# A change to a kernel

A Trainium2 kernel in raw Bass. Each change is traced through the code before it is run; then its result is given, and at the end why.

## The inputs

From the reference program:

~~~python
kernel_name = 'mk_vit_tower_d4_tok_img1024_r4_005dec'
~~~

The reference program's inputs, by name, type and shape:

~~~text
x: float32 [4, 512, 256, 4]
L0_tok_weight: float32 [256, 4]
L0_tok_weighted_sum: float32 [256, 256]
L0_attn_Wq: float32 [256, 256]
L0_attn_bq: float32 [256]
L0_attn_Wk: float32 [256, 256]
L0_attn_bk: float32 [256]
L0_attn_Wv: float32 [256, 256]
L0_attn_bv: float32 [256]
L0_attn_Wo: float32 [256, 256]
L0_attn_bo: float32 [256]
L0_attn_Wks: float32 [256]
L0_attn_bks: float32 []
L0_ffn_w_gate: float32 [768, 256]
L0_ffn_w_up: float32 [768, 256]
L0_ffn_w_down: float32 [256, 768]
L1_attn_wq: float32 [256, 256]
L1_attn_bq: float32 [256]
L1_attn_wk: float32 [256, 256]
L1_attn_bk: float32 [256]
L1_attn_wv: float32 [256, 256]
L1_attn_bv: float32 [256]
L1_attn_wo: float32 [256, 256]
L1_attn_bo: float32 [256]
L1_attn_gamma: float32 [256]
L1_attn_beta: float32 [256]
L1_attn_pe: float32 [1, 1250, 256]
L1_ffn_sim_matrix: float32 [256, 16]
L1_ffn_gates: float32 [16]
L1_ffn_q_proj: float32 [16, 256, 64]
L1_ffn_k_proj: float32 [16, 256, 64]
L1_ffn_v_proj: float32 [16, 256, 64]
L1_ffn_o_proj: float32 [16, 64, 256]
L2_attn_W_spin: float32 [256, 256]
L2_attn_b_spin: float32 [256]
L2_attn_W_global: float32 [256, 256]
L2_attn_W_J: float32 [256, 256]
L2_attn_beta: float32 [1]
L2_ffn_w_gate: float32 [704, 256]
L2_ffn_w_up: float32 [704, 256]
L2_ffn_w_down: float32 [256, 704]
L3_attn_qkv_w: float32 [256, 768]
L3_attn_qkv_b: float32 [768]
L3_attn_out_w: float32 [256, 256]
L3_attn_out_b: float32 [256]
L3_attn_g_attn: float32 [256]
L3_attn_b_attn: float32 [256]
L3_attn_g1: float32 [256]
L3_attn_b1: float32 [256]
L3_attn_g2: float32 [256]
L3_attn_b2: float32 [256]
L3_attn_w_ctx: float32 [256, 256]
L3_attn_w_x: float32 [256, 256]
L3_attn_b_inl: float32 [256]
L3_attn_ff_w1: float32 [256, 1024]
L3_attn_ff_b1: float32 [1024]
L3_attn_ff_w2: float32 [1024, 256]
L3_attn_ff_b2: float32 [256]
L3_ffn_attn_mask: bool [1024, 1024]
L3_ffn_Wg: float32 [256, 16]
L3_ffn_Wq: float32 [16, 256, 64]
L3_ffn_bq: float32 [16, 64]
L3_ffn_Wkv: float32 [16, 256, 128]
L3_ffn_bkv: float32 [16, 128]
L3_ffn_Wo: float32 [16, 64, 256]
L3_ffn_bo: float32 [256]
L3_ffn_ln_g: float32 [256]
L3_ffn_ln_b: float32 [256]
~~~

## The kernel

This version passes the check below. Parts that the changes do not touch are left out, as marked.

~~~python
from contextlib import ExitStack, contextmanager
import numpy as np
import concourse.bass as bass
import concourse.mybir as mybir
F32 = mybir.dt.float32
BF16 = mybir.dt.bfloat16
U32 = mybir.dt.uint32
ALU = mybir.AluOpType
ACT = mybir.ActivationFunctionType
AX = mybir.AxisListType
ds = bass.ds
P = 128
B, T, C = 4, 512, 256
N = B * T
NT = N // P
CT = C // P
TPB = T // P
# ... lines 18 to 29 left out
    def load(self, eng, dst, name, sem, pattern=None, **sizes):
        src = self.dram[name]
# ... lines 32 to 41 left out
def stage(k, name, sems, buffers=(), psum=()):
# ... lines 43 to 48 left out
        s.ps = ctx.enter_context(nc.psum_tensor(f"{name}_ps", [P, 8, 512], F32))
        s.block = ctx.enter_context(nc.Block())
# ... lines 51 to 54 left out
def clear_retired(k, pool):
    for x in k.to_clear:
        pool.sem_clear(x)
# ... lines 58 to 71 left out
    def link(self, ins):
        self.mark(ins)
        self.settle()
def copy_rows(ap, n):
    return ap.rearrange("p (a b) -> p a b", b=n)
# ... lines 77 to 83 left out
        ch = Chain(pool, s["c_pool"])
# ... lines 85 to 118 left out
        ch = Chain(dve, s["c_dve"])
# ... lines 120 to 144 left out
        xs, xsem = [s["x0b"], s["x1b"]], [s["x0"], s["x1"]]
# ... lines 146 to 162 left out
        def _(pool):
            clear_retired(k, pool)
            pool.wait_ge(s["w"], 32)
            nc.gpsimd.partition_broadcast(s["wd"][:, :], s["wd"][0:1, :], P).then_inc(s["wb"], 1)
            pool.wait_ge(s["wb"], 1)
            maker.gpsimd(pool)
# ... lines 169 to 207 left out
def attention(k, c, name, h, src, pre, w, out_mode, mask, x=None, ctx_out=None):
    nc = k.nc
    with ExitStack() as ctx:
        def sb(n, cols, dt=F32):
            return ctx.enter_context(nc.sbuf_tensor(f"{name}_{n}", [P, cols], dt))
# ... lines 213 to 216 left out
        scratch = nc.dram_tensor(f"{name}_scratch", [B, 3, 2, C, T], BF16, kind="Internal").ap()
# ... lines 218 to 225 left out
    G4 = TPB * C
# ... lines 227 to 232 left out
        xn = [s["xnb"][:, i * G4:(i + 1) * G4] for i in range(2)]
        xf = [s["xfb"][:, i * CT * T:(i + 1) * CT * T] for i in range(2)]
        part = [[t_[:, i * 4 * T:(i + 1) * 4 * T] for t_ in (s["hib"], s["midb"], s["lob"])] for i in range(2)]
        V_BANKS = (4, 5, 7)
        @s.block.gpsimd
        def _(pool):
            clear_retired(k, pool)
            if x is not None and pre == "pe":
                for b in range(B):
                    pool.wait_ge(s["xn"], b + 1)
                    nc.gpsimd.tensor_copy(x[:, b * G4:(b + 1) * G4], xn[b % 2]).then_inc(s["pool"], 1)
# ... lines 244 to 282 left out
                nc.vector.tensor_tensor(s["rb"][:, :], s["qfb"][:, :], part[b % 2][0], ALU.subtract
                                        ).then_inc(s["r"], 1)
# ... lines 285 to 294 left out
                nc.vector.tensor_tensor(part[b % 2][2], s["rb"][:, :], part[b % 2][1], ALU.subtract
                                        ).then_inc(s["lo"], 1)
# ... lines 297 to 361 left out
                for n, sem in ((0, s["hi"]), (1, s["mid"]), (2, s["lo"])):
# ... lines 363 to 375 left out
        def _(pool):
            clear_retired(k, pool)
# ... lines 378 to 434 left out
        def _(act):
            for b in range(B):
                for kt in range(TPB):
                    n = b * TPB + kt
                    act.wait_ge(s["mt"], n + 1)
                    nc.scalar.copy(maskt[:, n * T + kt * P:(n + 1) * T], bank(b, kt)[:, kt * P:]).then_inc(s["md"], 1)
def attention_core(k, c, name, scratch, v, att, mask, maskb, maskt):
# ... lines 442 to 450 left out
    with stage(k, name, sems, bufs) as s:
        G = GH * T
# ... lines 453 to 460 left out
        ld = [s["ld0"], s["ld1"], s["ld2"], s["ld3"]]
# ... lines 462 to 464 left out
        def run(eng, body, ch=None):
# ... lines 466 to 620 left out
            def spread_rows(x):
                dve.wait_ge(s["mc"], x.n + 1)
                nc.vector.tensor_copy(copy_rows(qs[x.g][96:P, :], T),
                                      mrow[x.par][96:P, None, :].to_broadcast([32, GH, T])).then_inc(s["rp"], 1)
# ... lines 625 to 705 left out
        def _(pool):
            clear_retired(k, pool)
            for t in range(NT):
                cols = slice(t * C, (t + 1) * C)
                y = ctx_out[:, cols] if out_mode == "ctx" else s["yb_"][:, t % 2 * C:(t % 2 + 1) * C]
                pool.wait_ge(s["yb"], t + 1)
                nc.gpsimd.tensor_tensor(res[:, cols], res[:, cols], y, ALU.add).then_inc(s["yd"], 1)
# ... lines 713 to 733 left out
        def _(act):
            for t in range(NT):
                act.wait_ge(s["tr"], t + 1)
                if t >= 4:
                    act.wait_ge(s["y"], t - 3)
                nc.scalar.copy(af[t % 4], s.ps[:, t % 4, 0:C]).then_inc(s["af"], 1)
        @s.block.vector
        def _(dve):
            for t in range(NT):
                y = ctx_out[:, t * C:(t + 1) * C] if out_mode == "ctx" else s["yb_"][:, t % 2 * C:(t % 2 + 1) * C]
                dve.wait_ge(s["y"], t + 1)
                if t >= 2 and out_mode != "ctx":
                    dve.wait_ge(s["yd"], t - 1)
                nc.vector.tensor_tensor(y, s.ps[:, 4 + t % 4, 0:C], w.bo[:, :], ALU.add).then_inc(s["yb"], 1)
def norm_tiles(k, dve, ch, s, src, dst, b, n):
    nc = k.nc
    G4 = TPB * C
    for j in range(TPB):
        last = nc.vector.bn_stats(s["stt"][:, j * 6:j * 6 + 6], src[:, ds(b * G4 + j * C, C)])
    ch.link(last)
    for j in range(TPB):
        last = nc.vector.bn_aggr(s["mv"][:, 2 * j:2 * j + 2], s["stt"][:, j * 6:j * 6 + 6])
# ... lines 756 to 759 left out
        last = nc.vector.tensor_scalar(dst[:, ds(b * G4 + j * C, C)], src[:, ds(b * G4 + j * C, C)],
                                       s["mv"][:, 2 * j:2 * j + 1], s["rsv"][:, j:j + 1], ALU.subtract, ALU.mult)
# ... lines 762 to 768 left out
    def _(pool):
        clear_retired(k, pool)
        pool.wait_ge(s["m"], 1)
        k.nc.gpsimd.partition_all_reduce(out, s["m1"][:, :], P, bass.bass_isa.ReduceOp.max).then_inc(s["all"], 1)
# ... lines 773 to 789 left out
def quantised_buffers(k, ctx, name):
    w = Weights()
    w.gate, w.up, w.down = (ctx.enter_context(k.nc.sbuf_tensor(f"{name}_{n}", [P, FT * C], F32))
# ... lines 793 to 796 left out
    W = FT * C
    @staticmethod
    def buffers(kind):
        W = WeightQuantiser.W
# ... lines 801 to 803 left out
        self.k, self.c, self.s, self.name, self.w, self.kind, self.bank = k, c, s, name, w, kind, bank
        self.chain = None
    def load(self, sp):
        W, s = self.W, self.s
# ... lines 808 to 811 left out
        nc, s, kind, W = self.k.nc, self.s, self.kind, self.W
        blk = 32 if kind == "int4" else 16
        NB = W // blk
        ch = self.chain = self.chain or Chain(dve, s["q_dve"])
# ... lines 816 to 838 left out
        nc, s, W = self.k.nc, self.s, self.W
# ... lines 840 to 860 left out
def quantised_ffn(k, c, h, w):
    nc = k.nc
    with ExitStack() as ctx:
        def sb(n, cols, dt=F32):
            return ctx.enter_context(nc.sbuf_tensor(f"f0_{n}", [P, cols], dt))
# ... lines 866 to 878 left out
        def integers(ch, out, v, r, top=QMAX):
# ... lines 880 to 885 left out
            def _(pool):
                clear_retired(k, pool)
                pool.wait_ge(s["m"], 1)
                nc.gpsimd.partition_all_reduce(col["maxx"], s["m1"][:, :], P, bass.bass_isa.ReduceOp.max).then_inc(s["all"], 1)
            @s.block.vector
            def _(dve):
                ch = Chain(dve, s["dve"])
                for b in range(B):
                    norm_tiles(k, dve, ch, s, h, x, b, b)
                    ch.link(nc.vector.tensor_reduce(s["mx"][:, ds(b, 1)], x[:, ds(b * TPB * C, TPB * C)], AX.X, ALU.max,
                                                    apply_absolute_value=True))
                nc.vector.tensor_reduce(s["m1"][:, :], s["mx"][:, :], AX.X, ALU.max).then_inc(s["m"], 1)
            @s.block.scalar
            def _(act):
                for b in range(B):
                    norm_sd(k, c, act, s, b)
        with ExitStack() as big:
            G = big.enter_context(nc.sbuf_tensor("f0_G", [P, FT * N], F32))
            U = big.enter_context(nc.sbuf_tensor("f0_U", [P, FT * N], F32))
            GB = TPB * C
            with stage(k, "f0u", ["dve", "xi", "tr", "xf", "gu", "ev", "seen", "m", "all"],
# ... lines 907 to 910 left out
                def _(pool):
                    clear_retired(k, pool)
                    pool.wait_ge(s["m"], 2)
                    for i, m in enumerate(("maxg", "maxu")):
                        nc.gpsimd.partition_all_reduce(col[m], s["m1"][:, i:i + 1], P,
                                                       bass.bass_isa.ReduceOp.max).then_inc(s["all"], 1)
# ... lines 917 to 940 left out
                def _(act):
                    for b in range(B):
# ... lines 943 to 946 left out
                        for m in range(2 * FT):
                            n = 2 * FT * b + m
                            act.wait_ge(s["gu"], n + 1)
                            dst = (G, U)[m % 2]
# ... lines 951 to 1050 left out
            with stage(k, "f0d", ["dve", "sc", "r", "o", "y", "yd"], [("ob", 2 * FT * T, F32)]) as s:
                ob = [s["ob"][:, i * FT * T:(i + 1) * FT * T] for i in range(2)]
                @s.block.gpsimd
                def _(pool):
                    clear_retired(k, pool)
# ... lines 1056 to 1082 left out
                def _(pe):
                    for b in range(B):
                        pe.wait_ge(s["o"], b + 1)
                        for j in range(TPB):
                            t = b * TPB + j
                            if t >= 4:
                                pe.wait_ge(s["yd"], t - 3)
# ... lines 1090 to 1094 left out
G4 = TPB * C
def fetch(k, sp, sem, items):
    for buf, inp, pattern, sizes in items:
        k.load(sp, buf, inp, sem, pattern, **sizes)
def spread_rows(k, pool, loaded, items, rows, sem):
    pool.wait_ge(loaded, 16 * len(items))
    for buf in rows:
        k.nc.gpsimd.partition_broadcast(buf, buf[0:1, :], P).then_inc(sem, 1)
STATS = [("stt", NT * 6, F32), ("mv", NT * 2, F32), ("sdv", NT, F32), ("rsv", NT, F32)]
def all_stats(k, dve, ch, s, src):
    nc = k.nc
    for t in range(NT):
        last = nc.vector.bn_stats(s["stt"][:, t * 6:(t + 1) * 6], src[:, t * C:(t + 1) * C])
    ch.link(last)
    for t in range(NT):
        last = nc.vector.bn_aggr(s["mv"][:, 2 * t:2 * t + 2], s["stt"][:, t * 6:t * 6 + 6])
    last.then_inc(s["var"], 1)
    dve.wait_ge(s["var"], 1)
    dve.wait_ge(s["sd"], 1)
    ch.link(nc.vector.reciprocal(s["rsv"][:, :], s["sdv"][:, :]))
def all_sd(k, c, act, s):
# ... lines 1116 to 1133 stand in the diff
               [("stt", TPB * 6, F32), ("mv", TPB * 2, F32), ("sdv", TPB, F32), ("rsv", TPB, F32)]) as s:
        if items:
            @s.block.sync
            def _(sp):
                fetch(k, sp, s["ld"], items)
                sp.wait_ge(s["ld"], 16 * len(items))
        @s.block.gpsimd
        def _(pool):
            clear_retired(k, pool)
            if items:
                spread_rows(k, pool, s["ld"], items, rows, s["b"])
            if gamma is not None:
                if rows:
                    pool.wait_ge(s["b"], len(rows))
                for b in range(B):
                    pool.wait_ge(s["gd"], b + 1)
                    dv = copy_rows(dst[:, b * G4:(b + 1) * G4], C)
                    nc.gpsimd.tensor_tensor(dv, dv, beta[:, None, :].to_broadcast([P, TPB, C]), ALU.add
                                            ).then_inc(s["bd"], 1)
        @s.block.vector
        def _(dve):
            ch = Chain(dve, s["dve"])
            def add(b):
                dve.wait_ge(s["bd"], b + 1)
                a = add_to[:, b * G4:(b + 1) * G4]
                nc.vector.tensor_tensor(a, a, dst[:, b * G4:(b + 1) * G4], ALU.add).then_inc(s["done"], 1)
            for b in range(B):
                norm_tiles(k, dve, ch, s, src, dst, b, b)
                if gamma is not None:
                    if b == 0 and rows:
                        dve.wait_ge(s["b"], len(rows))
                    dv = copy_rows(dst[:, b * G4:(b + 1) * G4], C)
# ... lines 1166 to 1172 left out
        def _(act):
            for b in range(B):
                norm_sd(k, c, act, s, b)
def pe_turn(k, c, ps, src, sem, width=C):
# ... lines 1177 to 1183 left out
def act_turn(k, act, ps, dst, wait, n, done):
    for a in range(2):
        act.wait_ge(wait, 2 * n + a + 1)
        k.nc.scalar.copy(copy_rows(dst, T)[:, :, a * 256:(a + 1) * 256], copy_rows(ps[:, a, :], 256)).then_inc(done, 1)
KP_ = ("(a p) n -> p a n", {"p": P})
def mixture(k, c, h):
    nc = k.nc
    E, HD = 16, 64
    with ExitStack() as ctx:
        def sb(n, cols, dt=F32):
            return ctx.enter_context(nc.sbuf_tensor(f"m_{n}", [P, cols], dt))
# ... lines 1195 to 1197 left out
        norm_all(k, c, "m_n", h, x,
                 items=[(copy_rows(wq[:, :], 3 * E * HD), "m_wqkv", *KP_), (copy_rows(wo[:, :], C), "m_wo", *KP_),
                        (copy_rows(sim[:, :], E), "m_sim", *KP_), (gates[0:1, :], "m_gates", None, {})],
                 rows=[gates[:, :]])
# ... lines 1202 to 1221 left out
            def _(pe):
                pe.wait_ge(s["sq"], 1)
                for i in range(CT):
                    mm = nc.tensor.matmul(s.ps[:, 0, 0:E], c.ones[:, :], s["sqb"][:, i * E:(i + 1) * E], start=i == 0,
                                          stop=i == CT - 1)
                mm.then_inc(s["nps"], 1)
            @s.block.scalar
            def _(act):
                nc.scalar.activation(gates[:, :], gates[:, :], ACT.Sigmoid).then_inc(s["sg"], 1)
                act.wait_ge(s["nps"], 1)
                nc.scalar.activation(s["rn"][:, :], s.ps[:, 0, 0:E], ACT.Sqrt).then_inc(s["sd"], 1)
# ... lines 1233 to 1243 left out
        def _(pool):
            clear_retired(k, pool)
            with pool.Fori(0, B) as b:
                pool.wait_ge(s["pj0"], b + 1)
                nc.gpsimd.tensor_copy(s["xsb"][:, :], x[:, ds(b * G4, G4)]).then_inc(s["xs"], 1)
# ... lines 1249 to 1257 left out
                        mm = nc.tensor.matmul(s.ps[:, 0, j * E:(j + 1) * E], s["xfb"][:, i * T + j * P:i * T + (j + 1) * P],
                                              sim[:, i * E:(i + 1) * E], start=i == 0, stop=i == CT - 1)
# ... lines 1260 to 1348 left out
        def _(pool):
            clear_retired(k, pool)
            with pool.Fori(0, B) as b:
                pool.wait_ge(s["tr"], b + 1)
                nc.gpsimd.tensor_copy(copy_rows(s["qsb"][:, :], 2 * HD),
                                      qkv[:, ds(b * TPB * 3 * HD, TPB * 3 * HD)].rearrange("p (t n) -> p t n", n=3 * HD)
                                      [:, :, 0:2 * HD]).then_inc(s["qs"], 1)
        @s.block.tensor
        def _(pe):
            pe.sem_inc(s["tr"], 1)
            pe.sem_inc(s["yd"], 1)
# ... lines 1360 to 1465 left out
def spin_attention(k, c, h, w2):
    nc = k.nc
    with ExitStack() as ctx:
        def sb(n, cols, dt=F32):
            return ctx.enter_context(nc.sbuf_tensor(f"p_{n}", [P, cols], dt))
        x, wsp, wj, wg, bc, br, beta = (sb("x", NT * C), sb("wsp", CT * C), sb("wj", CT * C), sb("wg", CT * C),
                                        sb("bc", CT), sb("br", C), sb("beta", 1))
        items = [(copy_rows(wsp[:, :], C), "p_wspin", *KP_), (copy_rows(wj[:, :], C), "p_wj", *KP_),
                 (copy_rows(wg[:, :], C), "p_wg", *KP_), (bc[:, :], "p_bcol", None, {}),
                 (br[0:1, :], "p_brow", None, {}), (beta[0:1, :], "p_beta", None, {})]
        rows = [br[:, :], beta[:, :]]
        S, E = sb("S", CT * N), sb("E", CT * N)
        st = sb("st", NT * C)
        W = CT * T
# ... lines 1480 to 1488 left out
            def _(pool):
                clear_retired(k, pool)
                spread_rows(k, pool, s["ld"], items, rows, s["b"])
            @s.block.sync
            def _(sp):
                fetch(k, sp, s["ld"], items)
                quantiser.load(sp)
# ... lines 1496 to 1611 left out
            def _(pool):
                clear_retired(k, pool)
                pool.sem_inc(s["sc"], NB)
                with pool.Fori(0, B // 2) as i:
                    for u in range(2):
                        pool.wait_ge(s["sc"], i * NB + NB)
                        nc.gpsimd.tensor_copy(es[u], E[:, ds(i * (2 * W) + u * W, W)]).then_inc(s["es"], 1)
# ... lines 1619 to 1684 left out
                        nc.vector.tensor_tensor(a, a, tho[j % 2], ALU.add).then_inc(s["yd"], 1)
# ... lines 1686 to 1700 left out
def fp4_ffn(k, c, h, w):
    nc = k.nc
    NP = NT // 2
    I = 704
    HI = I // 2
    XB, HB_ = 2 * C // 16, 2 * I // 16
    with ExitStack() as ctx:
        def sb(n, cols, dt=F32):
            return ctx.enter_context(nc.sbuf_tensor(f"f2_{n}", [P, cols], dt))
        x = sb("x", NT * C)
        norm_all(k, c, "f2_n", h, x)
        with stage(k, "f2a", ["dve", "dvex", "xq", "tr", "xf", "gu", "si", "mu", "hq", "ht", "hf", "y", "yd"],
# ... lines 1713 to 1719 left out
            def _(pool):
                clear_retired(k, pool)
# ... lines 1722 to 1780 left out
                    nc.vector.tensor_tensor(d, d, s.ps[:, 7, :], ALU.add).then_inc(s["yd"], 1)
# ... lines 1782 to 1826 left out
            def _(pe):
# ... lines 1828 to 1850 left out
                def down(i, u):
# ... lines 1852 to 1860 left out
                    if u == 0 and i:
                        pe.wait_ge(s["yd"], i)
# ... lines 1863 to 1881 left out
                        turn_x(i + 2)
STEPS, DT = 8, 0.1
def inertial_attention(k, c, h):
    nc = k.nc
    H4 = 1024
    HT = H4 // P
    with ExitStack() as ctx:
# ... lines 1889 to 2049 stand in the diff
                nc.gpsimd.tensor_tensor(d, d, x[:, b * G4:(b + 1) * G4], ALU.add).then_inc(s["hx"], 1)
        @s.block.tensor
        def _(pe):
            def down(b):
                pe.wait_ge(s["hd"], HT * (b + 1))
                for j in range(TPB):
                    n = TPB * b + j
                    if n >= 2:
                        pe.wait_ge(s["yd"], n - 1)
                    out = s.ps[:, 6 + n % 2, 0:C]
                    for i in range(HT):
                        mm = nc.tensor.matmul(out, hid[b % 2][:, i * T + j * P:i * T + (j + 1) * P],
# ... lines 2062 to 2071 stand in the diff
                for m in range(HT):
                    n = HT * b + m
                    if n >= 4:
                        pe.wait_ge(s["hd"], n - 3)
                    for i in range(CT):
                        mm = nc.tensor.matmul(s.ps[:, 2 + n % 4, :], w1[:, i * H4 + m * P:i * H4 + (m + 1) * P],
                                              xf[b % 2][:, i * T:(i + 1) * T], start=i == 0, stop=i == CT - 1)
                    mm.then_inc(s["hp"], 1)
                if b + 1 < B:
                    turn(b + 1)
                if b:
                    down(b - 1)
            down(B - 1)
        @s.block.scalar
# ... lines 2086 to 2092 stand in the diff
                    if b >= 2 and m == 0:
                        act.wait_ge(s["y"], TPB * (b - 1))
                    nc.scalar.activation(hid[b % 2][:, m * T:(m + 1) * T], s.ps[:, 2 + n % 4, :], ACT.Gelu,
                                         bias=b1[:, m:m + 1]).then_inc(s["hd"], 1)
        @s.block.vector
        def _(dve):
# ... lines 2099 to 2107 stand in the diff
                for j in range(TPB):
                    n = TPB * b + j
                    dve.wait_ge(s["y"], n + 1)
                    d = h[:, n * C:(n + 1) * C]
                    nc.vector.tensor_tensor(d, d, s.ps[:, 6 + n % 2, 0:C], ALU.add).then_inc(s["yd"], 1)
def last_norm(k, c, h, out):
    nc = k.nc
    with ExitStack() as ctx:
        x, g, b = (ctx.enter_context(nc.sbuf_tensor(f"l_{n}", [P, m], F32)) for n, m in
                   (("x", NT * C), ("g", C), ("b", C)))
        items = [(g[0:1, :], "l_g", None, {}), (b[0:1, :], "l_b", None, {})]
        with stage(k, "l_n", ["dve", "var", "sd", "g", "be", "added", "stored", "ld", "b"],
                   [("stt", NT * 6, F32), ("mv", NT * 2, F32), ("sdv", NT, F32), ("rsv", NT, F32), ("rs2", NT, F32),
                    ("v2", NT, F32)]) as s:
            mv = s["mv"][:, :].rearrange("p (t s) -> p t s", s=2)
            @s.block.vector
            def _(dve):
# ... lines 2125 to 2130 left out
                last.then_inc(s["var"], 1)
                dve.wait_ge(s["var"], 1)
                dve.wait_ge(s["sd"], 1)
                ch.link(nc.vector.reciprocal(s["rsv"][:, :], s["sdv"][:, :]))
                ch.link(nc.vector.tensor_tensor(s["v2"][:, :], mv[:, :, 1], s["rsv"][:, :], ALU.mult))
                nc.vector.tensor_tensor(s["v2"][:, :], s["v2"][:, :], s["rsv"][:, :], ALU.mult).then_inc(s["var"], 1)
                dve.wait_ge(s["sd"], 2)
                ch.link(nc.vector.reciprocal(s["rs2"][:, :], s["sdv"][:, :]))
                ch.link(nc.vector.tensor_tensor(s["rsv"][:, :], s["rsv"][:, :], s["rs2"][:, :], ALU.mult))
# ... lines 2140 to 2142 left out
                    nc.vector.tensor_tensor(hq, hq, x[:, q * G4:(q + 1) * G4], ALU.add).then_inc(s["added"], 1)
# ... lines 2144 to 2157 left out
            def _(act):
                act.wait_ge(s["var"], 1)
                nc.scalar.activation(s["sdv"][:, :], mv[:, :, 1], ACT.Sqrt, bias=c.eps[:, 0:1]).then_inc(s["sd"], 1)
                act.wait_ge(s["var"], 2)
                nc.scalar.activation(s["sdv"][:, :], s["v2"][:, :], ACT.Sqrt, bias=c.eps[:, 0:1]).then_inc(s["sd"], 1)
# ... lines 2163 to 2180 left out
def attention_weights(k, ctx, name, sparse=False, pre=None):
    nc = k.nc
    w = Weights()
    def sb(n, cols):
        return ctx.enter_context(nc.sbuf_tensor(f"{name}_{n}", [P, cols], F32))
    w.wqk, w.wv, w.wo = sb("wqk", CT * 2 * C), sb("wv", CT * C), sb("wo", CT * C)
# ... lines 2187 to 2192 left out
        w.gamma, w.beta = sb("gamma", C), sb("beta", C)
    w.loaded = nc.alloc_semaphore(f"{name}_loaded")
# ... lines 2195 to 2225 left out
        def _(dve):
            dve.wait_ge(w.loaded, w.loads)
            nc.vector.tensor_scalar(w.bqk[:, 0:2], w.bqk[:, 0:2], 0.25, None, ALU.mult).then_inc(s["q"], 1)
            if sparse:
                for i in range(CT):
                    nc.vector.tensor_copy(w.wks[:, i * P:(i + 1) * P],
                                          w.wksc[:, i:i + 1].to_broadcast([P, P])).then_inc(s["b"], 1)
    return w
def build(nc, dram, out):
    k = Core(nc, dram)
    with ExitStack() as top:
        def sb(n, cols, dt=F32):
            return top.enter_context(nc.sbuf_tensor(n, [P, cols], dt))
        c = Constants()
        c.ident, c.ones, c.eps = sb("ident", P), sb("ones", P), sb("eps", 1)
        c.magic, c.minus_magic = sb("magic", 1), sb("minus_magic", 1)
        c.identb, c.fold, c.tri, c.onesb, c.lnm, c.lnlo, c.causal = (
            sb(n, P, BF16) for n in ("identb", "fold", "tri", "onesb", "lnm", "lnlo", "causal"))
        c.before, c.future = (sb(n, TPB * T, BF16) for n in ("before", "future"))
# ... lines 2245 to 2252 left out
        with ExitStack() as ctx:
            w = attention_weights(k, ctx, "a1", pre="pe")
            x = ctx.enter_context(nc.sbuf_tensor("a1_x", [P, NT * C], F32))
            gamma, beta = (ctx.enter_context(nc.sbuf_tensor(f"a1_{n}", [P, C], F32)) for n in ("gamma", "beta"))
            attention(k, c, "a1", h, h, "pe", w, "x", None, x=x)
            norm_all(k, c, "a1_n", x, x, gamma, beta, add_to=h, items=[
                (gamma[0:1, :], "a1_gamma", None, {}), (beta[0:1, :], "a1_beta", None, {})],
                rows=[gamma[:, :], beta[:, :]])
        mixture(k, c, h)
        with ExitStack() as layer2:
            w2 = quantised_buffers(k, layer2, "f2")
# ... lines 2264 to 2267 left out
def kernel(**inputs):
# ... lines 2269 to 2273 left out
    lay = {
# ... lines 2275 to 2278 left out
    def column(*vs):
        return _np.concatenate([v.reshape(-1, P).T for v in vs], 1)
# ... lines 2281 to 2297 left out
    lay["p_wspin"], lay["p_wj"], lay["p_wg"] = (g[f"L2_attn_{n}"].T for n in ("W_spin", "W_J", "W_global"))
    lay["p_bcol"], lay["p_brow"] = column(g["L2_attn_b_spin"]), g["L2_attn_b_spin"][None]
    lay["p_beta"] = g["L2_attn_beta"][None]
    a = "L2_ffn_w_"
    lay["f2_gate"], lay["f2_up"] = (_np.pad(g[a + n], ((0, FF - 704), (0, 0))) for n in ("gate", "up"))
    lay["f2_down"] = _np.pad(g[a + "down"], ((0, 0), (0, FF - 704)))
    a = "L3_attn_"
    lay["a3_wqk"], lay["a3_wv"] = g[a + "qkv_w"][:, :2 * C], g[a + "qkv_w"][:, 2 * C:]
    lay["a3_bqk"], lay["a3_bv"] = column(g[a + "qkv_b"][:2 * C]), g[a + "qkv_b"][None, 2 * C:]
    lay["a3_wo"], lay["a3_bo"] = g[a + "out_w"], g[a + "out_b"][None]
# ... lines 2308 to 2315 stand in the diff
    dram = {n: nc.dram_tensor(f"in_{n}", v.shape, _mybir.dt.float32, kind="ExternalInput").ap()
            for n, v in lay.items()}
    out = nc.dram_tensor("result", (B, T, C), _mybir.dt.float32, kind="ExternalOutput").ap()
    build(nc, dram, out)
    r = _run(nc, [{f"in_{n}": v for n, v in lay.items()}], core_ids=[0])
    return r.results[0]["result"]
~~~

## The check

Each version is built for the chip and then run in the instruction-level simulator with its race detector on. The run must end, and the outputs must be finite and agree with the reference within bounds. A version can fail by a data race, a semaphore race, a deadlock, NaN or inf, wrong values, a read of memory that it has not written, or a refusal by the build. The simulator fills memory that was never written with NaN and refuses most reads of bytes that still belong to an earlier tile.

## Change 1, to the kernel above

~~~diff
--- before.py
+++ after.py
@@ -1116,18 +1116,6 @@
     act.wait_ge(s["var"], 1)
     k.nc.scalar.activation(s["sdv"][:, :], s["mv"][:, :].rearrange("p (t s) -> p t s", s=2)[:, :, 1], ACT.Sqrt,
                            bias=c.eps[:, 0:1]).then_inc(s["sd"], 1)
-def scaled_norm(k, ch, s, src, dst, gamma, b):
-    nc = k.nc
-    for t in range(b * TPB, (b + 1) * TPB):
-        last = nc.vector.tensor_scalar(dst[:, t * C:(t + 1) * C], src[:, t * C:(t + 1) * C],
-                                       s["mv"][:, 2 * t:2 * t + 1], s["rsv"][:, t:t + 1], ALU.subtract, ALU.mult)
-    ch.link(last)
-    dv = copy_rows(dst[:, b * G4:(b + 1) * G4], C)
-    nc.vector.tensor_tensor(dv, dv, gamma[:, None, :].to_broadcast([P, TPB, C]), ALU.mult).then_inc(s["gd"], 1)
-def add_beta(k, pool, s, dst, beta, b):
-    pool.wait_ge(s["gd"], b + 1)
-    dv = copy_rows(dst[:, b * G4:(b + 1) * G4], C)
-    k.nc.gpsimd.tensor_tensor(dv, dv, beta[:, None, :].to_broadcast([P, TPB, C]), ALU.add).then_inc(s["bd"], 1)
 def norm_all(k, c, name, src, dst, gamma=None, beta=None, add_to=None, items=(), rows=()):
     nc = k.nc
     with stage(k, name, ["dve", "var", "sd", "gd", "bd", "done", "ld", "b"],
@@ -1889,161 +1877,214 @@
         def sb(n, cols, dt=F32):
             return ctx.enter_context(nc.sbuf_tensor(f"i_{n}", [P, cols], dt))
         x, cx = sb("x", NT * C), sb("cx", NT * C)
-        norm_all(k, c, "i_n", h, x)
+        wc, wx, w1, w2 = sb("wc", CT * C), sb("wx", CT * C), sb("w1", CT * H4), sb("w2", HT * C)
+        bi, b1, b2, gb1, gb2 = sb("bi", CT), sb("b1", HT), sb("b2", C), sb("gb1", 2 * CT), sb("gb2", 2 * CT)
+        items = [(b2[0:1, :], "i_b2", None, {}), (gb1[:, :], "i_gb1", None, {}), (gb2[:, :], "i_gb2", None, {}),
+                 (copy_rows(wc[:, :], C), "i_wctx", *KP_), (copy_rows(wx[:, :], C), "i_wx", *KP_),
+                 (copy_rows(w1[:, :], H4), "i_w1", *KP_), (copy_rows(w2[:, :], C), "i_w2", *KP_),
+                 (bi[:, :], "i_binl", None, {}), (b1[:, :], "i_b1", None, {})]
+        norm_all(k, c, "i_n", h, x, items=items, rows=[b2[:, :]])
         with ExitStack() as inner:
             w = attention_weights(k, inner, "a3", pre="affine")
             attention(k, c, "a3", h, x, "affine", w, "ctx", "causal", x=x, ctx_out=cx)
-        wc, wx, w1, w2 = sb("wc", CT * C), sb("wx", CT * C), sb("w1", CT * H4), sb("w2", HT * C)
-        bi, b1, b2, g1, be1, g2, be2 = (sb("bi", CT), sb("b1", HT), sb("b2", C), sb("g1", C), sb("be1", C),
-                                        sb("g2", C), sb("be2", C))
-        items = [(g1[0:1, :], "i_g1", None, {}), (be1[0:1, :], "i_be1", None, {}),
-                 (g2[0:1, :], "i_g2", None, {}), (be2[0:1, :], "i_be2", None, {}), (b2[0:1, :], "i_b2", None, {}),
-                 (copy_rows(wc[:, :], C), "i_wctx", *KP_), (copy_rows(wx[:, :], C), "i_wx", *KP_),
-                 (copy_rows(w1[:, :], H4), "i_w1", *KP_), (copy_rows(w2[:, :], C), "i_w2", *KP_),
-                 (bi[:, :], "i_binl", None, {}), (b1[:, :], "i_b1", None, {})]
         xs = sb("xs", NT * C)
-        rows = [g1[:, :], be1[:, :], g2[:, :], be2[:, :], b2[:, :]]
-        with ExitStack() as inner:
-            xf, cf, z = (inner.enter_context(nc.sbuf_tensor(f"i_{n}", [P, CT * N], F32)) for n in ("xf", "cf", "z"))
-            with stage(k, "i_t", ["ld", "b", "dve", "var", "sd", "gd", "bd", "z", "tr", "xf", "trc", "cf", "cp", "cd"],
-                       [("cfb", 2 * CT * T, F32)] + STATS) as s:
-                ctxf = [s["cfb"][:, i * CT * T:(i + 1) * CT * T] for i in range(2)]
-                @s.block.sync
-                def _(sp):
-                    fetch(k, sp, s["ld"], items)
-                @s.block.gpsimd
-                def _(pool):
-                    clear_retired(k, pool)
-                    nc.gpsimd.memset(z[:, :], 0.0).then_inc(s["z"], 1)
-                    spread_rows(k, pool, s["ld"], items, rows, s["b"])
-                    pool.wait_ge(s["b"], len(rows))
-                    for b in range(B):
-                        add_beta(k, pool, s, xs, be1, b)
-                @s.block.tensor
-                def _(pe):
-                    for b in range(B):
-                        pe_turn(k, c, s.ps[:, 2:4, :], cx[:, b * G4:(b + 1) * G4], s["trc"])
-                        pe.wait_ge(s["cf"], 2 * b + 2)
-                        if b == 0:
-                            pe.wait_ge(s["ld"], 16 * len(items))
-                        for m in range(CT):
-                            if b >= 2:
-                                pe.wait_ge(s["cd"], 2 * b - 3 + m)
-                            for i in range(CT):
-                                mm = nc.tensor.matmul(s.ps[:, 4 + (2 * b + m) % 4, :],
-                                                      wc[:, i * C + m * P:i * C + (m + 1) * P],
-                                                      ctxf[b % 2][:, i * T:(i + 1) * T], start=i == 0, stop=i == CT - 1)
-                            mm.then_inc(s["cp"], 1)
-                        if b:
-                            pe.wait_ge(s["xf"], 2 * b)
-                        pe.wait_ge(s["bd"], b + 1)
-                        pe_turn(k, c, s.ps, xs[:, b * G4:(b + 1) * G4], s["tr"])
-                @s.block.scalar
-                def _(act):
-                    all_sd(k, c, act, s)
-                    for b in range(B):
-                        act_turn(k, act, s.ps[:, 2:4, :], ctxf[b % 2], s["trc"], b, s["cf"])
-                        for m in range(CT):
-                            act.wait_ge(s["cp"], 2 * b + m + 1)
-                            nc.scalar.activation(cf[:, m * N + b * T:m * N + (b + 1) * T],
-                                                 s.ps[:, 4 + (2 * b + m) % 4, :], ACT.Identity,
-                                                 bias=bi[:, m:m + 1]).then_inc(s["cd"], 1)
-                @s.block.vector
-                def _(dve):
-                    ch = Chain(dve, s["dve"])
-                    all_stats(k, dve, ch, s, x)
-                    dve.wait_ge(s["b"], len(rows))
-                    scaled_norm(k, ch, s, x, xs, g1, 0)
-                    for b in range(B):
-                        if b + 1 < B:
-                            scaled_norm(k, ch, s, x, xs, g1, b + 1)
-                        for a in range(2):
-                            dve.wait_ge(s["tr"], 2 * b + a + 1)
-                            nc.vector.tensor_copy(copy_rows(xf[:, :], N)[:, :, b * T + a * 256:b * T + (a + 1) * 256],
-                                                  copy_rows(s.ps[:, a, :], 256)).then_inc(s["xf"], 1)
-            with stage(k, "i_s", ["mm", "arg", "u", "d", "z", "xs"], [("arg0", B * CT * T, F32), ("d0", B * CT * T, F32)]) as s:
-                def chunk(v, b):
-                    return copy_rows(v[:, :], N)[:, :, b * T:(b + 1) * T]
-                def slot(v, b):
-                    return copy_rows(v[:, b * CT * T:(b + 1) * CT * T], T)
-                @s.block.tensor
-                def _(pe):
-                    pe.sem_inc(s["mm"], 1)
-                    with pe.Fori(0, STEPS) as i:
-                        for b in range(B):
-                            pe.wait_ge(s["xs"], 4 * i + b + 1)
-                            for m in range(CT):
-                                for f in range(CT):
-                                    mm = nc.tensor.matmul(s.ps[:, 2 * b + m, :], wx[:, f * C + m * P:f * C + (m + 1) * P],
-                                                          xf[:, f * N + b * T:f * N + (b + 1) * T], start=f == 0,
-                                                          stop=f == CT - 1)
-                            mm.then_inc(s["mm"], 1)
-                @s.block.vector
-                def _(dve):
-                    dve.sem_inc(s["xs"], B)
-                    def finish(n, b):
-                        dve.wait_ge(s["d"], n)
-                        nc.vector.scalar_tensor_tensor(chunk(z, b), chunk(z, b), 1.0 - DT, slot(s["d0"], b), ALU.mult,
-                                                       ALU.add).then_inc(s["z"], 1)
-                        dve.wait_ge(s["z"], n)
-                        nc.vector.scalar_tensor_tensor(chunk(xf, b), chunk(z, b), DT * DT, chunk(xf, b), ALU.mult,
-                                                       ALU.add).then_inc(s["xs"], 1)
-                    with dve.Fori(0, STEPS) as i:
-                        for b in range(B):
-                            dve.wait_ge(s["mm"], 4 * i + b + 2)
-                            nc.vector.tensor_tensor(slot(s["arg0"], b), s.ps[:, 2 * b:2 * b + 2, :], chunk(cf, b),
-                                                    ALU.add).then_inc(s["arg"], 1)
-                            if b:
-                                finish(4 * i + b, b - 1)
-                        finish(4 * i + B, B - 1)
-                @s.block.scalar
-                def _(act):
-                    with act.Fori(0, STEPS) as i:
-                        for b in range(B):
-                            act.wait_ge(s["arg"], 4 * i + b + 1)
-                            nc.scalar.activation(slot(s["arg0"], b), slot(s["arg0"], b), ACT.Tanh).then_inc(s["u"], 1)
-                @s.block.gpsimd
-                def _(pool):
-                    clear_retired(k, pool)
-                    with pool.Fori(0, STEPS) as i:
-                        for b in range(B):
-                            pool.wait_ge(s["u"], 4 * i + b + 1)
-                            nc.gpsimd.tensor_tensor(slot(s["d0"], b), slot(s["arg0"], b), chunk(xf, b),
-                                                    ALU.subtract).then_inc(s["d"], 1)
-            with stage(k, "i_b", ["tr", "x"]) as s:
-                @s.block.gpsimd
-                def _(pool):
-                    clear_retired(k, pool)
-                @s.block.tensor
-                def _(pe):
-                    for n in range(NT // 2):
-                        if n >= 4:
-                            pe.wait_ge(s["x"], n - 3)
-                        for u in range(2):
-                            for i in range(CT):
-                                last = nc.tensor.transpose(s.ps[:, n % 4, u * C + i * P:u * C + (i + 1) * P],
-                                                           xf[:, i * N + (2 * n + u) * P:i * N + (2 * n + u + 1) * P],
-                                                           c.ident[:, :])
-                        last.then_inc(s["tr"], 1)
-                @s.block.vector
-                def _(dve):
-                    for n in range(NT // 2):
-                        dve.wait_ge(s["tr"], n + 1)
-                        d = x[:, n * 2 * C:(n + 1) * 2 * C]
-                        nc.vector.tensor_tensor(d, d, s.ps[:, n % 4, :], ALU.add).then_inc(s["x"], 1)
-        gelu_ffn(k, c, h, x, xs, g2, be2, w1, b1, w2, b2, HT)
-def gelu_ffn(k, c, h, x, xs, g2, be2, w1, b1, w2, b2, HT):
+        inertial_steps(k, c, x, cx, xs, wc, wx, bi, gb1)
+        gelu_ffn(k, c, h, x, xs, gb2, w1, b1, w2, b2, HT)
+def turn_chunk(k, c, bank, src, i):
+    for j in range(TPB):
+        last = k.nc.tensor.transpose(bank[:, j * P:(j + 1) * P], src[:, j * C + i * P:j * C + (i + 1) * P],
+                                     c.ident[:, :])
+    return last
+def plain_norm(k, ch, s, src, dst, b):
+    for t in range(b * TPB, (b + 1) * TPB):
+        last = k.nc.vector.tensor_scalar(dst[:, t * C:(t + 1) * C], src[:, t * C:(t + 1) * C],
+                                         s["mv"][:, 2 * t:2 * t + 1], s["rsv"][:, t:t + 1], ALU.subtract, ALU.mult)
+    return last
+def inertial_steps(k, c, x, cx, xs, wc, wx, bi, gb1):
+    nc = k.nc
+    W = CT * T
+    with stage(k, "i_s", ["dve", "var", "sd", "nd", "trc", "ctx", "cp", "cf", "hi", "rest", "mid", "parts", "trx", "xf",
+                          "mm", "arg", "u", "z", "xn", "w", "back", "added"],
+               [("xfb", B * W, F32), ("ub", B * W, F32), ("zb", B * W, F32), ("cfb", B * W, F32),
+                ("hib", B * T, BF16), ("midb", B * T, BF16), ("lob", B * T, BF16), ("rb", B * T, F32)] + STATS) as s:
+        xf, u, z, cf, wv = ([t_[:, b * W:(b + 1) * W] for b in range(B)]
+                            for t_ in (s["xfb"], s["ub"], s["zb"], s["cfb"], xs))
+        hi, mid, lo, rest = ([t_[:, b * T:(b + 1) * T] for b in range(B)]
+                             for t_ in (s["hib"], s["midb"], s["lob"], s["rb"]))
+        @s.block.gpsimd
+        def _(pool):
+            clear_retired(k, pool)
+            for b in range(B):
+                pool.wait_ge(s["hi"], b + 1)
+                nc.gpsimd.tensor_tensor(rest[b], cf[b][:, T:W], hi[b], ALU.subtract).then_inc(s["rest"], 1)
+            for b in range(B):
+                pool.wait_ge(s["mid"], b + 1)
+                nc.gpsimd.tensor_tensor(lo[b], rest[b], mid[b], ALU.subtract).then_inc(s["parts"], 1)
+        @s.block.tensor
+        def _(pe):
+            def turn_context(b):
+                for i in range(CT):
+                    if b:
+                        pe.wait_ge(s["ctx"], 2 * (b - 1) + i + 1)
+                    turn_chunk(k, c, s.ps[:, 4 + i, :], cx[:, b * G4:(b + 1) * G4], i).then_inc(s["trc"], 1)
+            def turn_state(b):
+                pe.wait_ge(s["nd"], b + 1)
+                for i in range(CT):
+                    if b:
+                        pe.wait_ge(s["xf"], 2 * (b - 1) + i + 1)
+                    turn_chunk(k, c, s.ps[:, 6 + i, :], xs[:, b * G4:(b + 1) * G4], i).then_inc(s["trx"], 1)
+            def context(b):
+                pe.wait_ge(s["ctx"], 2 * b + 2)
+                if b >= 2:
+                    pe.wait_ge(s["cf"], 2 * (b - 1))
+                for m in range(CT):
+                    for f in range(CT):
+                        mm = nc.tensor.matmul(s.ps[:, 2 * (b % 2) + m, :], wc[:, f * C + m * P:f * C + (m + 1) * P],
+                                              z[b][:, f * T:(f + 1) * T], start=f == 0, stop=f == CT - 1)
+                    mm.then_inc(s["cp"], 1)
+            def step(n, b):
+                for q, part in enumerate((hi, mid, lo)):
+                    if n == 0 and q == 0:
+                        pe.wait_ge(s["parts"], b + 1)
+                    if n and q == 0:
+                        pe.wait_ge(s["u"], 2 * (B * (n - 1) + b) + 2)
+                    nc.tensor.matmul(s.ps[:, 2 * b + 1, :], c.identb[:, :], part[b], start=q == 0, stop=False)
+                if n:
+                    pe.wait_ge(s["xn"], B * (n - 1) + b + 1)
+                else:
+                    pe.wait_ge(s["xf"], 2 * b + 2)
+                for m in range(CT):
+                    for f in range(CT):
+                        mm = nc.tensor.matmul(s.ps[:, 2 * b + m, :], wx[:, f * C + m * P:f * C + (m + 1) * P],
+                                              xf[b][:, f * T:(f + 1) * T], start=m == 0 and f == 0, stop=f == CT - 1)
+                    mm.then_inc(s["mm"], 1)
+            turn_context(0)
+            turn_context(1)
+            context(0)
+            turn_context(2)
+            context(1)
+            turn_context(3)
+            turn_state(0)
+            context(2)
+            turn_state(1)
+            context(3)
+            turn_state(2)
+            turn_state(3)
+            pe.wait_ge(s["cf"], 2 * B)
+            pe.wait_ge(s["hi"], B)
+            step(0, 0)
+            step(0, 1)
+            pe.wait_ge(s["xf"], 2 * B)
+            step(0, 2)
+            step(0, 3)
+            for n in range(1, STEPS):
+                for b in range(B):
+                    step(n, b)
+            for b in range(B):
+                pe.wait_ge(s["u"], 2 * B * (STEPS - 1) + 2 * b + 2)
+                pe.wait_ge(s["xn"], B * (STEPS - 1) + b + 1)
+                for j in range(TPB):
+                    for i in range(CT):
+                        last = nc.tensor.transpose(s.ps[:, 2 * b + j // 2, j % 2 * C + i * P:j % 2 * C + (i + 1) * P],
+                                                   xf[b][:, i * T + j * P:i * T + (j + 1) * P], c.ident[:, :])
+                last.then_inc(s["back"], 1)
+        @s.block.scalar
+        def _(act):
+            def turned_context(b):
+                for i in range(CT):
+                    act.wait_ge(s["trc"], 2 * b + i + 1)
+                    nc.scalar.copy(z[b][:, i * T:(i + 1) * T], s.ps[:, 4 + i, :]).then_inc(s["ctx"], 1)
+            def context_out(b):
+                for m in range(CT):
+                    act.wait_ge(s["cp"], 2 * b + m + 1)
+                    nc.scalar.activation(cf[b][:, m * T:(m + 1) * T], s.ps[:, 2 * (b % 2) + m, :], ACT.Identity,
+                                         bias=bi[:, m:m + 1]).then_inc(s["cf"], 1)
+                act.wait_ge(s["cf"], 2 * b + 2)
+                nc.scalar.copy(hi[b], cf[b][:, T:W]).then_inc(s["hi"], 1)
+            def turned_state(b):
+                for i in range(CT):
+                    act.wait_ge(s["trx"], 2 * b + i + 1)
+                    nc.scalar.activation(xf[b][:, i * T:(i + 1) * T], s.ps[:, 6 + i, :], ACT.Identity,
+                                         scale=gb1[:, i:i + 1], bias=gb1[:, CT + i:CT + i + 1]).then_inc(s["xf"], 1)
+            def middle(b):
+                act.wait_ge(s["rest"], b + 1)
+                nc.scalar.copy(mid[b], rest[b]).then_inc(s["mid"], 1)
+            turned_context(0)
+            turned_context(1)
+            all_sd(k, c, act, s)
+            context_out(0)
+            turned_context(2)
+            context_out(1)
+            turned_context(3)
+            turned_state(0)
+            context_out(2)
+            turned_state(1)
+            context_out(3)
+            middle(0)
+            middle(1)
+            turned_state(2)
+            turned_state(3)
+            middle(2)
+            middle(3)
+            for n in range(STEPS):
+                for b in range(B):
+                    at = B * n + b
+                    act.wait_ge(s["arg"], at + 1)
+                    nc.scalar.activation(u[b][:, 0:T], u[b][:, 0:T], ACT.Tanh).then_inc(s["u"], 1)
+                    act.wait_ge(s["mm"], 2 * at + 2)
+                    nc.scalar.activation(u[b][:, T:W], s.ps[:, 2 * b + 1, :], ACT.Tanh).then_inc(s["u"], 1)
+        @s.block.vector
+        def _(dve):
+            ch = Chain(dve, s["dve"])
+            all_stats(k, dve, ch, s, x)
+            for b in range(B):
+                plain_norm(k, ch, s, x, xs, b).then_inc(s["nd"], 1)
+            def argument(n, b):
+                dve.wait_ge(s["mm"], 2 * (B * n + b) + 1)
+                if n:
+                    dve.wait_ge(s["z"], B * (n - 1) + b + 1)
+                nc.vector.tensor_tensor(u[b][:, 0:T], s.ps[:, 2 * b, :], cf[b][:, 0:T], ALU.add).then_inc(s["arg"], 1)
+            def move(n, b):
+                at = B * n + b
+                dve.wait_ge(s["u"], 2 * at + 2)
+                if n:
+                    dve.wait_ge(s["w"], at - B + 1)
+                    nc.vector.tensor_tensor(z[b], u[b], wv[b], ALU.add).then_inc(s["z"], 1)
+                else:
+                    dve.wait_ge(s["xf"], 2 * b + 2)
+                    nc.vector.tensor_tensor(z[b], u[b], xf[b], ALU.subtract).then_inc(s["z"], 1)
+                dve.wait_ge(s["z"], at + 1)
+                dve.wait_ge(s["mm"], 2 * at + 2)
+                nc.vector.scalar_tensor_tensor(xf[b], z[b], DT * DT, xf[b], ALU.mult, ALU.add).then_inc(s["xn"], 1)
+                if n + 1 < STEPS:
+                    dve.wait_ge(s["trx"], 2 * b + 2)
+                    dve.wait_ge(s["xn"], at + 1)
+                    nc.vector.scalar_tensor_tensor(wv[b], z[b], 1.0 - DT, xf[b], ALU.mult, ALU.subtract
+                                                   ).then_inc(s["w"], 1)
+            def back(b):
+                dve.wait_ge(s["back"], b + 1)
+                d = x[:, b * G4:(b + 1) * G4].rearrange("p (u n) -> p u n", u=2)
+                nc.vector.tensor_tensor(d, d, s.ps[:, 2 * b:2 * b + 2, :], ALU.add).then_inc(s["added"], 1)
+            argument(0, 0)
+            for n in range(STEPS):
+                for b in range(B):
+                    if b + 1 < B:
+                        argument(n, b + 1)
+                    elif n + 1 < STEPS:
+                        argument(n + 1, 0)
+                    move(n, b)
+            for b in range(B):
+                back(b)
+def gelu_ffn(k, c, h, x, xs, gb2, w1, b1, w2, b2, HT):
     nc = k.nc
     H4 = HT * P
-    with stage(k, "i_f", ["dve", "var", "sd", "gd", "bd", "xb", "tr", "xf", "hp", "hd", "y", "hx", "yd"],
+    with stage(k, "i_f", ["dve", "var", "sd", "nd", "xb", "tr", "xf", "hp", "hd", "y", "hx", "yd"],
                [("xfb", 2 * CT * T, F32), ("hid", 2 * HT * T, F32)] + STATS) as s:
         xf = [s["xfb"][:, i * CT * T:(i + 1) * CT * T] for i in range(2)]
         hid = [s["hid"][:, i * HT * T:(i + 1) * HT * T] for i in range(2)]
         @s.block.gpsimd
         def _(pool):
             clear_retired(k, pool)
-            for b in range(B):
-                add_beta(k, pool, s, xs, be2, b)
             for b in range(B):
                 pool.wait_ge(s["xb"], b + 1)
                 d = h[:, b * G4:(b + 1) * G4]
@@ -2062,10 +2103,11 @@
                                               w2[:, i * C:(i + 1) * C], start=i == 0, stop=i == HT - 1)
                     mm.then_inc(s["y"], 1)
             def turn(b):
-                pe.wait_ge(s["bd"], b + 1)
-                if b:
-                    pe.wait_ge(s["xf"], 2 * b)
-                pe_turn(k, c, s.ps, xs[:, b * G4:(b + 1) * G4], s["tr"])
+                pe.wait_ge(s["nd"], b + 1)
+                for i in range(CT):
+                    if b:
+                        pe.wait_ge(s["xf"], 2 * (b - 1) + i + 1)
+                    turn_chunk(k, c, s.ps[:, i, :], xs[:, b * G4:(b + 1) * G4], i).then_inc(s["tr"], 1)
             turn(0)
             for b in range(B):
                 pe.wait_ge(s["xf"], 2 * b + 2)
@@ -2086,7 +2128,10 @@
         def _(act):
             all_sd(k, c, act, s)
             for b in range(B):
-                act_turn(k, act, s.ps, xf[b % 2], s["tr"], b, s["xf"])
+                for i in range(CT):
+                    act.wait_ge(s["tr"], 2 * b + i + 1)
+                    nc.scalar.activation(xf[b % 2][:, i * T:(i + 1) * T], s.ps[:, i, :], ACT.Identity,
+                                         scale=gb2[:, i:i + 1], bias=gb2[:, CT + i:CT + i + 1]).then_inc(s["xf"], 1)
                 for m in range(HT):
                     n = HT * b + m
                     act.wait_ge(s["hp"], n + 1)
@@ -2099,9 +2144,10 @@
             ch = Chain(dve, s["dve"])
             all_stats(k, dve, ch, s, x)
             for b in range(B):
-                scaled_norm(k, ch, s, x, xs, g2, b)
+                plain_norm(k, ch, s, x, xs, b).then_inc(s["nd"], 1)
             for b in range(B):
                 dx = copy_rows(x[:, b * G4:(b + 1) * G4], C)
+                dve.wait_ge(s["nd"], b + 1)
                 nc.vector.tensor_tensor(dx, dx, b2[:, None, :].to_broadcast([P, TPB, C]), ALU.add).then_inc(s["xb"], 1)
             for b in range(B):
                 dve.wait_ge(s["hx"], b + 1)
@@ -2308,8 +2354,8 @@
     lay["a3_gamma"], lay["a3_beta"] = g[a + "g_attn"][None], g[a + "b_attn"][None]
     lay["i_wctx"], lay["i_wx"], lay["i_w1"], lay["i_w2"] = (g[a + n] for n in ("w_ctx", "w_x", "ff_w1", "ff_w2"))
     lay["i_binl"], lay["i_b1"] = column(g[a + "b_inl"]), column(g[a + "ff_b1"])
-    for n, m in (("b2", "ff_b2"), ("g1", "g1"), ("be1", "b1"), ("g2", "g2"), ("be2", "b2")):
-        lay[f"i_{n}"] = g[a + m][None]
+    lay["i_b2"] = g[a + "ff_b2"][None]
+    lay["i_gb1"], lay["i_gb2"] = column(g[a + "g1"], g[a + "b1"]), column(g[a + "g2"], g[a + "b2"])
     lay["l_g"], lay["l_b"] = g["L3_ffn_ln_g"][None], g["L3_ffn_ln_b"][None]
     lay = {n: _np.ascontiguousarray(v) for n, v in lay.items()}
     nc = _bacc.Bacc("TRN2", target_bir_lowering=False, num_devices=1)
~~~

### Trace

1. Diff hunks, in order.
 - `scaled_norm` and `add_beta` are removed.
 - Layer 3 loads its weights in `norm_all(... items=items, rows=[b2[:, :]])` before attention; `gb1`, `gb2` are [128, 4] and replace four [128, 256] rows.
 - Stages `i_t`, `i_s`, `i_b` become one `i_s`: 22 semaphores, PSUM banks 0-7, new buffers `ub`, `zb`, `cfb`, `hib`, `midb`, `lob`, `rb`; `xs` doubles as `wv`.
 - `gelu_ffn`: semaphore `nd` replaces `gd`/`bd`; `turn` goes by channel chunk into banks 0 and 1; ACT applies gamma and beta; `dve.wait_ge(s["nd"], b + 1)` is added before the b2 add.
 - The host layout gets `i_b2`, `i_gb1`, `i_gb2`.

2. Removed helpers and early loads. The printed callers of both helpers are the replaced lines; `norm_all` does its own beta add. Does anything read `b2` or the weights before they land? `sp.wait_ge(s["ld"], 16 * len(items))` stands in `norm_all`, and Pool waits for the same count before it broadcasts `b2`. The readers sit in later blocks. `mixture` makes the same kind of call with rows and no gamma, but what a block's end guarantees is not in the printed lines.

3. Layout of `gb1`. `column` makes channel i*128+p sit at row p, column i. Concatenation of g1 and b1 gives columns 0, 1 for gamma and 2, 3 for beta. ACT uses `scale=gb1[:, i:i + 1]` and `bias=gb1[:, CT + i:CT + i + 1]` on chunk i, whose partitions are those channels. The affine therefore equals the old multiply and add.

4. Space. x, cx, xs, h take 64 KiB; wc, wx, w1, w2 take 20; `xfb`, `ub`, `zb`, `cfb` take 64; the three bf16 parts take 12; `rb` takes 8; statistics under 1. About 170 KiB plus constants whose printed part is near 11 KiB, against some 208 KiB usable. During a3 attention about 21 KiB more is resident; the attention buffers are left out, so that total cannot be formed.

5. Start-up order in `i_s`: can PE and ACT block each other?
 - PE `turn_context(0)` gives `trc` 2; ACT copies, `ctx` 2. `turn_context(1)` waits `ctx` 1 then 2, giving `trc` 4.
 - ACT `all_sd` waits `var`, which DVE raises without needing PE.
 - `context(0)` needs `ctx` 2 and gives `cp` 2; `turn_context(2)` needs `ctx` 3, 4. ACT `context_out(0)` takes `cp` 1, 2, gives `cf` 2, then `turned_context(2)` takes `trc` 5, 6.
 - `context(1)` and `turn_context(3)` (`ctx` 5, 6) follow. `turn_state(0)` needs `nd` 1. `context(2)` needs `ctx` 6 and `cf` 2, which precede it on ACT.
 - `turn_state(1)` needs `xf` 1, 2; `context(3)` needs `ctx` 8 and `cf` 4; `turn_state(2)` needs `xf` 3, 4, raised before ACT stops for `rest` in `middle(0)`.
 - Pool's four `rest` subtractions need `hi` 4, raised by `context_out(3)`, ahead of `middle(0)`. No cycle appears.

6. PSUM handover. Banks 0-3 carry context results; `context(2)` reuses 0, 1 after `cf` 2. `step(0, 0)` and `step(0, 1)` enter banks 0-3 after `pe.wait_ge(s["cf"], 2 * B)`. Banks 4, 5 were read by the `ctx` copies, and `context(3)` already waited `ctx` 8. Banks 6, 7 are released by `pe.wait_ge(s["xf"], 2 * B)`.

7. Accumulation. Could the state matmul erase the seed in bank 2b+1? The hi identity matmul has `start=q == 0`; mid and lo add. For m=0, f=0, `start` is true but targets bank 2b. For m=1 it is false, so both products add to the seed. The Trainium skill's PSUM page says `first_mm` clears only the bank containing the output, over the written quadrants. The seed survives. Three bf16 pieces carry the fp32 context value closely; both seed operands are bf16.

8. Parts. ACT copies `hi` after waiting `cf` 2b+2. Pool waits `hi`, writes `rest`; ACT waits `rest`, writes `mid`; Pool waits `mid`, writes `lo` and raises `parts`. That chain also orders Pool's own reread of `rest`. PE waits `hi` 4 and `parts` b+1. Pool touches only SBUF here.

9. Recurrence by hand. First trip: z = u - xf, xf += 0.01 z, wv = 0.9 z - xf. Next: z = u + wv = 0.9 z_old + u - xf. This matches the old update with z starting at zero, and `wv` is not needed after step 7.

10. Buffer reuse in `move`. (0,0): DVE waits `u` 2 and `xf` 2, writes z, waits `z` 1 and `mm` 2, so PE has finished reading xf[0]. `z[0]` held the context turn, whose PE reader `context(0)` finished earlier in PE order. `wv[0]` overwrites `xs` after `trx` 2, when its transposes are done, and after `xn` 1.
 Middle, n=3, b=2: at=14; `w` 11 proves the step-2 write of wv[2] and its reads complete. `z` 15 closes the wv read before its next overwrite. Last (7,3): at=31 waits `u` 64, `w` 28, `mm` 64; no `w` follows.

11. Could a new argument overwrite `u` too soon? `argument(3, 2)` waits `z` 4*2+2+1=11, so z(2,2) has read u[2]. ACT's second-half write follows its wait for `arg` 15, which that argument raises. Both halves are covered.

12. Step loop progress and banks. DVE runs argument(0,0), argument(0,1), move(0,0), and so on, with argument(1,0) ahead of move(0,3). argument(1,0) needs `mm` 9, from PE step(1,0), which needs `u` 2 and `xn` 1; move(0,0) has supplied it. At step(1,0) the seed enters bank 1 after `u` 2, so ACT's read is over. Bank 0 is overwritten after `xn` 1, behind argument(0,0). During m=1, DVE reads bank 2b while PE writes 2b+1: different banks.

13. Return path. Transposes wait `u` 58+2b and `xn` 29+b, so both banks 2b and 2b+1 have been read. Token chunk j goes to bank 2b+j//2, column j%2*256, matching `d` as [128, 2, 512]. DVE waits `back` b+1 and adds one PSUM and one SBUF operand, as VectorE allows.

14. `gelu_ffn`. For b=0, PE waits `nd` 1 and fills banks 0, 1; ACT takes `tr` 1, 2. For b=3, i=1, PE waits `xf` 6 before overwriting bank 1. xf[b % 2] is reread safely, because `turn(b + 1)` follows the b-1 and b matmuls on PE and TensorE matmuls complete in order. With beta folded into ACT, Pool's removed wait guarded only the removed add. The b2 add on x waits `nd` b+1, after the norm has read that block.

15. Semaphore races: each new semaphore is raised by one engine only (`u`, `xf`, `cf`, `ctx` by ACT; `mm`, `trc`, `trx` by PE; `rest`, `parts` by Pool; `z`, `xn`, `w`, `nd` by DVE), so each count names one instruction. Which semaphores `clear_retired` clears is set in unseen lines.

16. Weighing. No fault is found in printed lines. The riskiest access is the reuse of `xs` as `wv`, closed by `dve.wait_ge(s["trx"], 2 * b + 2)`; next is the PSUM seed in bank 2b+1, closed by the `u` wait and the false `start`. What remains is the unsummable attention space. The version is expected to pass.

Verdict before the run: it passes the check (chance of passing: 86 in 100).

### Result

The version passed the check. It also gave the right result on a Trainium2 chip.

## Why change 1 passed

A near version failed with a data race:

~~~text
RaceCondition: Single-core race (core 0)
WRITE(i_x) without proper synchronization with prior op READ(i_x) which is DVE instruction #2334, but this WRITE is only synchronized with DVE instructions through #2333.
Prior Instruction I-16306 : DVE TensorScalarPtr wait:S[i_f_dve]>=2 out=[dt.float32@i_xs_set:[[4096, 128], [1, 256]]] in=[dt.float32@i_x_set:[[4096, 128], [1, 256]], dt.float32@i_f_mv_set:[[32, 128], [1, 1]], dt.float32@i_f_rsv_set:[[16, 128], [1, 1]]] op0=AluOpType.subtract reverse0=False op1=AluOpType.mult reverse1=False apply_transpose=False is_tensor_scalar_addr=False is_scalar_tensor_tensor=False is_tensor_tensor_scan=False negate_second_output=False 
[cut]
~~~

From that version to this one:

~~~diff
--- before.py
+++ after.py
@@ -2148,4 +2148,5 @@
             for b in range(B):
                 dx = copy_rows(x[:, b * G4:(b + 1) * G4], C)
+                dve.wait_ge(s["nd"], b + 1)
                 nc.vector.tensor_tensor(dx, dx, b2[:, None, :].to_broadcast([P, TPB, C]), ALU.add).then_inc(s["xb"], 1)
             for b in range(B):
~~~

The easiest place to break is the in-place b2 add in `gelu_ffn`: `dx` is a block of `x`, and DVE's own `plain_norm` reads that block earlier. The old `scaled_norm` called `ch.link(last)` after its four reads, so DVE waited for them. `plain_norm` only returns `last`, whose increment goes to `nd`, and nothing else makes DVE wait for it before the add.

`dve.wait_ge(s["nd"], b + 1)` restores the order: `nd` reaches b+1 when the fourth norm of block b finishes, and the four run on one in-order queue.

The near version lacked only this line. Its message names the read, DVE instruction #2334, a TensorScalarPtr from `i_x` to `i_xs` that waits for `S[i_f_dve]>=2`. `all_stats` links twice, so it is likely the t=0 norm, and #2333 likely the reciprocal. The write is not printed; it is likely the b=0 add, synchronized only through #2333.

The deciding rule is the message's: issue order on DVE does not count as synchronization between a read and a later write of the same bytes. The Trainium skill says a semaphore is needed for a same-engine read after a write; its measurements do not cover a write after a read. Whether the near version would go wrong on the chip was not run.

The trace in hindsight. The forecast was right. Step 14 decided it: "The b2 add on x waits `nd` b+1, after the norm has read that block" is exactly the line whose absence raced. Step 16 nevertheless ranked the reuse of `xs` as `wv` as the riskiest access and did not name this one. The pass settles step 4's open total for attention, which rested on left-out buffers, and the clearing of semaphores left open in step 15, as far as the build and simulator go; the chip also gave the right result.

To carry over. When a helper that waited on its own reads is replaced by one that only signals another engine, check each later in-place write by the same engine to the buffer it read. When it covers a block that was read in several parts, as here, such a write needs a wait or an explicit drain that covers those reads to pass the race detector.
